# A change to a kernel

A Trainium2 kernel in Tile. Each change is traced through the code before it is run; then its result is given, and at the end why.

## The inputs

From the reference program:

~~~python
kernel_name = 'mk_recurrent_d2_jaxref_r8_d9c046'
~~~

The reference program's inputs, by name, type and shape:

~~~text
L0_attn_x: float32 [4, 1024, 128]
L0_attn_Wq: float32 [128, 128]
L0_attn_bq: float32 [128]
L0_attn_Wk: float32 [128, 128]
L0_attn_bk: float32 [128]
L0_attn_Wv: float32 [128, 128]
L0_attn_bv: float32 [128]
L0_attn_Wo: float32 [128, 128]
L0_attn_bo: float32 [128]
L0_attn_rel_table: float32 [255, 8]
L0_ffn_gate_w: float32 [128, 8]
L0_ffn_gate_b: float32 [8]
L0_ffn_expert_w: float32 [8, 128, 128]
L0_ffn_expert_b: float32 [8, 128]
L1_attn_Wq: float32 [128, 128]
L1_attn_Wk: float32 [128, 128]
L1_attn_Wv: float32 [128, 128]
L1_attn_Wo: float32 [128, 128]
L1_attn_lq1: float32 [8]
L1_attn_lk1: float32 [8]
L1_attn_lq2: float32 [8]
L1_attn_lk2: float32 [8]
L1_ffn_router_w: float32 [8, 128]
L1_ffn_w1: float32 [8, 256, 128]
L1_ffn_b1: float32 [8, 256]
L1_ffn_w2: float32 [8, 128, 256]
L1_ffn_b2: float32 [8, 128]
~~~

## The kernel

This version passes the check below. Parts that the changes do not touch are left out, as marked.

~~~python
import math
from contextlib import ExitStack
import concourse.bass as bass
import concourse.tile as tile
from concourse import mybir
from concourse._compat import with_exitstack
from concourse.masks import make_identity
F32 = mybir.dt.float32
BF16 = mybir.dt.bfloat16
I32 = mybir.dt.int32
AF = mybir.ActivationFunctionType
ALU = mybir.AluOpType
AX = mybir.AxisListType
P = 128
NB = 4
NT = 8
S = NT * P
NH = 16
HD = 8
HG = 4
NG = NH // HG
NQ = 4
NE = 8
FF = 256
EPS = 1e-5
LAMBDA_INIT = 0.8 - 0.6 * math.exp(-0.3 * 6)
FMAX = 3.4028234663852886e38
# ... lines 28 to 30 left out
BW = 3 * P
NS = 72
NR = 75
VW = P + NE
QP = 5
@with_exitstack
def tile_two_layers(ctx: ExitStack, tc: tile.TileContext, a: dict, out: bass.AP):
    nc = tc.nc
    keep = ctx.enter_context(tc.tile_pool(name="keep", bufs=1))
    kept = ctx.enter_context(tc.tile_pool(name="kept", bufs=1, space=bass.MemoryType.DRAM))
    x1d = [kept.tile([P, NT, P], F32, tag=f"x1d{b}", name=f"x1d{b}") for b in range(NB)]
    g1d = [kept.tile([P, NT, P], F32, tag=f"g1d{b}", name=f"g1d{b}") for b in range(NB)]
# ... lines 43 to 49 left out
def both_layers(ctx, tc, a, out, x1d, g1d, flag):
    nc = tc.nc
    const = ctx.enter_context(tc.tile_pool(name="const", bufs=1))
    one = ctx.enter_context(tc.tile_pool(name="one", bufs=1))
    two = ctx.enter_context(tc.tile_pool(name="two", bufs=2))
    three = ctx.enter_context(tc.tile_pool(name="three", bufs=3))
    four = ctx.enter_context(tc.tile_pool(name="four", bufs=4))
# ... lines 57 to 61 left out
    ps_o = ctx.enter_context(tc.tile_pool(name="ps_o", bufs=1, space=bass.MemoryType.PSUM))
    ps_m = ctx.enter_context(tc.tile_pool(name="ps_m", bufs=1, space=bass.MemoryType.PSUM))
    def bank():
        return ps_m.tile([P, 512], F32, tag="bank", name="bank")
    def small(shape, tag, dtype=F32):
        return two.tile(shape, dtype, tag=tag, name=tag)
    def big(name, shape=(P, NT, P), dtype=F32):
        return four.tile(list(shape), dtype, tag="big", name=name)
    def over(t, shape):
        return t.unsqueeze(2).to_broadcast(shape)
    ident = const.tile([P, P], F32, tag="ident", name="ident")
    make_identity(nc, ident)
    identb = const.tile([P, P], BF16, tag="identb", name="identb")
# ... lines 75 to 81 stand in the diff
            part = srcs[k : k + 4]
            ps = bank()
            for m, src in enumerate(part):
                nc.tensor.transpose(ps[:, m * P : (m + 1) * P], src, ident)
            (nc.scalar.copy if act else nc.vector.tensor_copy)(
                dst[:, k : k + len(part), :],
                ps[:, : len(part) * P].rearrange("p (m f) -> p m f", f=P),
            )
    def column(name):
        return load([P, 1], name, a[name].rearrange("(p o) -> p o", o=1))
    def spread(name, n):
# ... lines 93 to 98 stand in the diff
        for m, w in enumerate(("Wq", "Wk", "Wv", "Wo")):
            nc.sync.dma_start(nat[:, m, :], a[pre + w])
        wt = const.tile([P, 4, P], F32, tag=pre + "wt", name=pre + "wt")
        transposed(wt, [nat[:, m, :] for m in range(4)])
# ... lines 103 to 118 stand in the diff
    order = const.tile([P, NE], F32, tag="order", name="order")
    nc.gpsimd.iota(
        order,
        pattern=[[1, NE]],
        base=-NE,
        channel_multiplier=0,
        allow_small_or_imprecise_dtypes=True,
    )
    def triangle(tag, pattern, channel):
        wide = one.tile([P, P], F32, tag="wide", name="wide")
# ... lines 129 to 131 left out
            in_=wide,
            compare_op=ALU.is_ge,
            fill=MASK,
            base=0,
            pattern=[[pattern, P]],
            channel_multiplier=channel,
        )
        t = const.tile([P, P], BF16, tag=tag, name=tag)
        nc.vector.tensor_copy(t, wide)
# ... lines 141 to 155 stand in the diff
    fs = const.tile([NS, 256], BF16, tag="fs", name="fs")
    def position_table():
        flip = const.tile([P, P], F32, tag="flip", name="flip")
        nc.gpsimd.memset(flip, 0.0)
        nc.gpsimd.affine_select(
            out=flip,
            in_=flip,
            compare_op=ALU.not_equal,
            fill=1.0,
            base=-(P - 1),
            pattern=[[1, P]],
# ... lines 167 to 175 stand in the diff
                lhsT=rep.rearrange("p h d -> p (h d)"),
                rhs=flip[:n, P - n :],
# ... lines 178 to 194 stand in the diff
    lam = const.tile([P, 1], F32, tag="lam", name="lam")
# ... lines 196 to 211 stand in the diff
        nc.tensor.transpose(ps[:, 32 : 32 + NE], rn, ident[:NE, :NE])
        nc.vector.tensor_copy(b1t, ps[:, : 2 * NE])
        nc.vector.tensor_copy(wvs[1][:, P:], ps[:, 32 : 32 + NE])
        dots = one.tile([P, 2], F32, tag="dots", name="dots")
        for k in range(2):
            prod = small([P, HD], "lprod")
            nc.vector.tensor_tensor(prod, lv[2 * k], lv[2 * k + 1], ALU.mult)
            nc.vector.tensor_reduce(dots[:, k : k + 1], prod, AX.X, ALU.add)
        ex = one.tile([P, 2], F32, tag="lexp", name="lexp")
        nc.scalar.activation(ex, dots, AF.Exp)
        nc.vector.tensor_tensor(lam, ex[:, 0:1], ex[:, 1:2], ALU.subtract)
        nc.vector.tensor_scalar(lam, lam, LAMBDA_INIT, None, ALU.add)
    stacks = []
    for m in range(2):
        pair = []
        for side in "lr":
            t = const.tile([NR, HG, S], BF16, tag=f"ks{side}{m}", name=f"ks{side}{m}")
            pair.append(t)
        stacks.append(pair)
    pos_tiles = []
    for m in range(2):
        t = const.tile([P, HG, GW], F32, tag=f"pos{m}", name=f"pos{m}")
        pos_tiles.append(t)
    skews = []
    for m in range(3):
        t = dconst.tile([P, HG, GW], F32, tag=f"skew{m}", name=f"skew{m}")
        skews.append(t)
    o_ps = ps_o.tile([P, 512], F32, tag="o", name="o")
    nc.vector.memset(o_ps, 0.0)
    turns = {"ks": 0, "pos": 0, "skew": 0}
    todo, urgent, searches, taken = {}, {}, {}, set()
    clock = [None]
    def after(n, f):
        if clock[0] is None or n == 0:
            f()
# ... lines 247 to 259 stand in the diff
    class Sequence:
        def __init__(self, layer, b):
            self.layer, self.b, self.projected = layer, b, {}
    class Step:
        def __init__(self, q, g, t):
            self.q, self.g, self.t = q, g, t
# ... lines 266 to 272 stand in the diff
        if q.layer == 0 and q.b == 0:
            q.x = x0
            return
        q.x = big("x")
        nc.sync.dma_start(q.x, source(q))
    def source(q):
# ... lines 279 to 305 stand in the diff
        half = range(4 * k, 4 * k + 4)
        transposed(q.xnT[:, 4 * k : 4 * k + 4, :], [q.xn[:, n, :] for n in half])
    def project(q, which, k):
        wt = layers[q.layer]
        flat = q.xnT.rearrange("p n t -> p (n t)")
        if k == 0:
            dsts = [big("QT" if which == 0 else "KT", (P, S))]
            if q.layer == 0 and which == 1:
                dsts.append(big("KR", (P, S)))
            q.projected[which] = dsts
        dsts = q.projected[which]
        cols = slice(k * 512, (k + 1) * 512)
        ps = bank()
        nc.tensor.matmul(ps, lhsT=wt[:, which, :], rhs=flat[:, cols], start=True, stop=True)
        if which == 0 and q.layer == 0:
            nc.vector.tensor_scalar(dsts[0][:, cols], ps, bq, HD**-0.5, ALU.add, ALU.mult)
        elif which == 0:
            nc.vector.tensor_scalar(dsts[0][:, cols], ps, HD**-0.5, None, ALU.mult)
        elif q.layer == 0:
            nc.vector.tensor_scalar(dsts[0][:, cols], ps, bias_l, None, ALU.add)
            nc.vector.tensor_scalar(dsts[1][:, cols], ps, bias_r, None, ALU.add)
        else:
            nc.vector.tensor_copy(dsts[0][:, cols], ps)
    def values_of(q, blocks):
# ... lines 330 to 335 left out
        ps = bank()
# ... lines 337 to 344 left out
        for m, k in enumerate(blocks):
            part = ps[:, m * VW : m * VW + P].rearrange("p (h d) -> p h d", h=n)
            dst = q.va[:, k, :, 1:]
            if q.layer == 0:
                bias = bv.rearrange("p (h d) -> p h d", h=n)
                nc.vector.tensor_tensor(dst, part, bias, ALU.add)
            else:
                nc.vector.tensor_copy(dst, part)
        raw = ps[:, : len(blocks) * VW].rearrange("p (m w) -> p m w", w=VW)[:, :, P:]
        dst = q.lg[:, blocks[0] : blocks[-1] + 1, :]
        if q.layer == 0:
            full = [P, len(blocks), NE]
            nc.vector.tensor_tensor(dst, raw, gate_b.unsqueeze(1).to_broadcast(full), ALU.add)
        else:
            nc.vector.tensor_copy(dst, raw)
    def sizes(q, which, x):
        nc.vector.tensor_tensor_reduce(
            out=big("squares", (P, S)),
            in0=x,
            in1=x,
            scale=1.0,
            scalar=0.0,
            op0=ALU.mult,
# ... lines 368 to 374 stand in the diff
        else:
            q.kd = [
                dram.tile([NH * 3 * HD, S], BF16, tag=f"kd{m}", name=f"kd{m}")
                for m in range(len(q.projected[1]))
# ... lines 379 to 408 stand in the diff
        nc.vector.tensor_reduce(mx, lg, AX.X, ALU.max)
        at = small(full, tag + "at")
        nc.vector.tensor_tensor(at, lg, over(mx, full), ALU.is_equal)
        orders = order.unsqueeze(1).to_broadcast(full)
        nc.vector.tensor_tensor(at, at, orders, ALU.mult)
        first = small([P, NT], tag + "first")
        nc.vector.tensor_reduce(first, at, AX.X, ALU.min)
        hot = small(full, tag + "hot")
        nc.vector.tensor_tensor(hot, orders, over(first, full), ALU.is_equal)
        return mx, hot
    def route(q):
        full = [P, NT, NE]
        lg = q.lg
        if q.layer == 0:
            _, q.w = first_max(lg, "r1")
            return
        m1, hot1 = first_max(lg, "r1")
        after(1, lambda: second_expert(q, m1, hot1))
    def second_expert(q, m1, hot1):
        full = [P, NT, NE]
        lg = q.lg
        rest = small(full, "rest8")
        nc.vector.tensor_scalar(rest, hot1, -1.0, 1.0, ALU.mult, ALU.add)
# ... lines 432 to 438 left out
    def expert_weight(q, hot1, hot2, p2):
        full = [P, NT, NE]
# ... lines 441 to 451 left out
        ps = bank()
# ... lines 453 to 458 left out
        ps = bank()
# ... lines 460 to 471 left out
    def experts0(q, n, k):
        ps = bank()
# ... lines 474 to 480 left out
        part = two.tile([P, 4, P], F32, tag="part", name="part")
# ... lines 482 to 487 left out
        def add():
            nc.gpsimd.tensor_tensor(part[:, 0:2], part[:, 0:2], part[:, 2:4], ALU.add)
            for m in range(2):
                nc.gpsimd.tensor_tensor(q.g[:, n, :], q.g[:, n, :], part[:, m], ALU.add)
        after(1, add)
    def expert_tables():
        w1t = pos_tiles[0].rearrange("p h (c f) -> p (h c) f", f=P)
        w2t = pos_tiles[1].rearrange("p h (c f) -> p (h c) f", f=P)
        nc.sync.dma_start(w1t, w1d)
        nc.sync.dma_start(w2t, w2d)
        return w1t, w2t
    def hidden(q, half, e):
        w1t, _ = q.tables
        ps = ps_t.tile([P, 2, 512], F32, tag="st", name="hid_ps")
# ... lines 502 to 510 left out
        for c in range(2):
            nc.scalar.activation(
                h[:, c, :], ps[:, c, :], AF.Gelu, bias=b1t[:, 2 * e + c : 2 * e + c + 1]
            )
        q.hid[half, e] = h
    def experts1(q, half, e):
        _, w2t = q.tables
        h = q.hid.pop((half, e))
        ps = bank()
# ... lines 520 to 526 left out
                    stop=(c == 1),
                )
        part = two.tile([P, 4, P], F32, tag="part", name="part")
        nc.vector.tensor_tensor(
            part,
            ps.rearrange("p (m f) -> p m f", f=P),
            q.w[:, 4 * half : 4 * half + 4, e : e + 1].to_broadcast([P, 4, P]),
            ALU.mult,
        )
# ... lines 536 to 559 stand in the diff
        if k == 0:
            st.pos[m] = two.tile([P, HG, BW], F32, tag="rows", name="rows")
        rows = st.pos[m]
        ps = bank()
        for j in range(2):
            nc.tensor.matmul(
                ps[:, j * 256 : (j + 1) * 256],
                lhsT=st.qs[:NS, 2 * k + j, m * P : (m + 1) * P],
                rhs=fs,
# ... lines 569 to 571 left out
        nc.scalar.copy(
            rows[:, 2 * k : 2 * k + 2, 0:256], ps.rearrange("p (m v) -> p m v", v=256)
# ... lines 574 to 577 left out
        st.pos[m] = (skew, rows)
        after(
            1,
            lambda: nc.gpsimd.tensor_copy(
                rows[:, :, 256:], rows[:, :, 255:256].to_broadcast([P, HG, P])
# ... lines 583 to 585 left out
    def position_keys(st, m):
        i = 2 * st.t + m
        skew, rows = st.pos[m]
        pos = turn("pos", pos_tiles)
        at, c0, n = (0, P, 2 * P) if i == 0 else (P, 0, 2 * P) if i == NT - 1 else (0, 0, BW)
# ... lines 591 to 604 left out
        st.pos[m] = pos
    def score_jobs(st):
        q = st.q
        jobs = []
        for m in range(2):
# ... lines 610 to 612 left out
            if q.layer == 0:
                lo = first_key(i)
                left, right = list(range(lo)), list(range(lo + 3, NT))
                extra = left.pop() if left else right.pop(0)
# ... lines 617 to 621 left out
            first = min(n, 4)
# ... lines 623 to 634 left out
    def score(ps, st, m, j, keys, lo, hi, stop=True):
# ... lines 636 to 642 left out
    def near0(st, m, j, lo, extra):
# ... lines 644 to 646 left out
        ps = ps_s.tile([P, 512], F32, tag="s", name="s")
        score(ps[:, :BW], st, m, j, left, lo, lo + 3)
        score(ps[:, BW:], st, m, j, left if extra < lo else right, extra, extra + 1)
        nc.vector.tensor_tensor_reduce(
# ... lines 651 to 653 left out
            scale=1.0,
# ... lines 655 to 659 left out
    def far0(st, m, j, runs):
        ps = ps_s.tile([P, 512], F32, tag="s", name="s")
        at = 0
# ... lines 663 to 672 left out
        ps = ps_s.tile([P, 512], F32, tag="s", name="s")
# ... lines 674 to 698 left out
    def lower(st, m, j):
        i = 2 * st.t + m
        lo = (max(i - 1, 0) - first_key(i)) * P
        hi = (min(i + 2, NT) - first_key(i)) * P
        cols = st.sp[m][:, j * BW + lo : j * BW + hi]
        nc.scalar.activation(cols, cols, AF.Identity, bias=st.nm[:, m, j : j + 1])
    def split_maxima(st):
        st.m3 = four.tile([P, 2, 3, HG], BF16, tag="m3", name="m3")
        rest = four.tile([P, 2, HG], F32, tag="mrest", name="mrest")
        src = st.nm
        for y in range(3):
            nc.vector.tensor_copy(st.m3[:, :, y, :], src)
            if y < 2:
                nc.vector.tensor_tensor(rest, src, st.m3[:, :, y, :], ALU.subtract)
                src = rest
    def spread_maxima(st):
        ps = bank()
# ... lines 716 to 726 left out
    def turned_scores(st, jb):
        q, t = st.q, st.t
        keys = q.ks[st.g]
        ps = ps_t.tile([P, HG, 2 * P], F32, tag="st", name="st")
        skip = P if q.layer and jb == 2 * t + 1 else 0
        def direct(j, side, lo, hi, stop=True):
# ... lines 733 to 739 left out
        for j in range(HG):
# ... lines 741 to 761 left out
            else:
                for m in range(2):
                    if abs(away[m]) <= 1:
                        at = j * BW + (jb - first_key(2 * t + m)) * P
# ... lines 766 to 770 left out
        eT = three.tile([P, HG, 2 * P], F32, tag="eT", name="eT")
        nc.scalar.activation(eT[:, :, skip:], ps[:, :, skip:], AF.Exp)
        return eT, skip
    def weigh(st, jb, eT, skip):
        q = st.q
        for j in range(HG):
            h = st.g * HG + j
            va = q.va[:, jb, h if q.layer == 0 else h // 2, :]
            nc.tensor.matmul(
                o_ps[32 * j : 32 * j + va.shape[-1], skip : 2 * P],
                lhsT=va,
                rhs=eT[:, j, skip:],
                start=(jb == st.blocks[0]),
                stop=(jb == st.blocks[-1]),
                tile_position=(0, 32 * j),
            )
    def take_sums(st):
        st.os = two.tile([P, 2 * P], F32, tag="os", name="os")
        nc.vector.tensor_copy(st.os, o_ps[:, : 2 * P])
    def finish_step(st):
# ... lines 791 to 797 stand in the diff
            )
        rows = ps[:, : 2 * P].rearrange("p (m j w) -> p m j w", m=2, w=32)
        rinv = small([P, 2, HG], "rinv")
        nc.vector.reciprocal(rinv, rows[:, :, :, 0])
        o = q.o[:, 2 * t : 2 * t + 2, g * 32 : (g + 1) * 32]
        if q.layer == 0:
            nc.vector.tensor_tensor(
                o.rearrange("p m (j d) -> p m j d", d=HD),
                rows[:, :, :, 1 : 1 + HD],
                rinv.unsqueeze(3).to_broadcast([P, 2, HG, HD]),
                ALU.mult,
            )
            return
        second = rinv.rearrange("p m (h two) -> p m h two", two=2)[:, :, :, 1]
        nc.vector.tensor_scalar(second, second, lam, None, ALU.mult)
        both = small([P, 2, HG, 2 * HD], "both")
        nc.vector.tensor_tensor(
            both,
            rows[:, :, :, 1 : 1 + 2 * HD],
            rinv.unsqueeze(3).to_broadcast([P, 2, HG, 2 * HD]),
            ALU.mult,
        )
        halves = both.rearrange("p m (h two) d -> p m h two d", two=2)
        def first_less_second():
            for m in range(2):
                nc.gpsimd.tensor_tensor(
                    o[:, m].rearrange("p (h d) -> p h d", d=2 * HD),
                    halves[:, m, :, 0, :],
                    halves[:, m, :, 1, :],
                    ALU.subtract,
                )
        after(1, first_less_second)
    def norm_heads(q):
        rows = q.o.rearrange("p i (h d) -> p (i h) d", d=2 * HD)
        n = NT * NH // 2
        full = [P, n, 2 * HD]
# ... lines 834 to 849 stand in the diff
            q.xr = big("xr")
            nc.sync.dma_start(q.xr, source(q))
        half = range(4 * k, 4 * k + 4)
        transposed(q.oT[:, 4 * k : 4 * k + 4, :], [q.o[:, n, :] for n in half])
    def output(q, k):
        ps = bank()
        for m in range(4):
            nc.tensor.matmul(
                ps[:, m * P : (m + 1) * P],
                lhsT=q.oT[:, 4 * k + m, :],
                rhs=layers[q.layer][:, 3, :],
# ... lines 861 to 863 left out
        half = slice(4 * k, 4 * k + 4)
        s = two.tile([P, 4, P], F32, tag="part", name="s_sb")
        part = ps.rearrange("p (m f) -> p m f", f=P)
        if q.layer == 0:
            nc.vector.tensor_tensor(s, part, bo.unsqueeze(1).to_broadcast([P, 4, P]), ALU.add)
        else:
            nc.vector.tensor_tensor(s, part, q.g[:, half, :], ALU.mult)
        def residual():
            if q.layer == 0:
                nc.gpsimd.tensor_tensor(s, s, q.g[:, half, :], ALU.mult)
            nc.gpsimd.tensor_tensor(s, s, q.xr[:, half, :], ALU.add)
        def store():
            if q.layer == 0:
                nc.sync.dma_start(x1d[q.b][:, half, :], s)
            else:
                to = out[q.b, k * 512 : (k + 1) * 512, :]
                nc.sync.dma_start(to.rearrange("(n p) d -> p n d", p=P), s)
        after(1, residual)
        after(3, store)
    seqs = [Sequence(layer, b) for layer in range(2) for b in range(NB)]
    steps, begin, slots = [], [], []
    for q in seqs:
        q.ks, q.hid = {}, {}
        q.first = len(slots)
        for g in range(NG):
            for t in range(NQ):
                st = Step(q, g, t)
                steps.append(st)
                begin.append(len(slots))
                slots += [(st, jb) for jb in st.blocks]
        q.last = len(slots)
    early = []
    def at(slot, f, where=None):
        slot = math.floor(slot)
        if slot < 0:
            early.append((slot, len(early), f))
# ... lines 900 to 906 stand in the diff
        st = steps[n]
        jobs = score_jobs(st)
        times = []
        for k in reversed(range(len(jobs))):
            due = min(due - 1 / RATE[st.q.layer], begin[n] - LEAD[st.q.layer])
            times.append(due)
        job_slots.append((n, jobs, times[::-1]))
    for n, jobs, times in reversed(job_slots):
        st = steps[n]
        q = st.q
        first = times[0]
# ... lines 918 to 924 stand in the diff
                for k in range(2):
                    s = math.floor(need) - 12 + 2 * k
                    at(s, lambda st=st, m=m, k=k: position_rows(st, m, k))
                    taken.add(s)
                at(need - 4, lambda st=st, m=m: position_keys(st, m))
        for f, s in zip(jobs, times):
            at(s, f, searches)
        cut = 2 * HG if q.layer == 0 else st.searches
        for m, end in ((0, times[cut - 1]), (1, times[-1])):
            at(end + 1, lambda st=st, m=m: maxima(st, m))
            if q.layer == 0:
                for j in range(HG):
                    at(end + 1 + j, lambda st=st, m=m, j=j: lower(st, m, j))
# ... lines 938 to 944 stand in the diff
        for which in range(2):
            work += [(lambda w=which, k=k: project(q, w, k), True) for k in range(2)]
            work.append((lambda w=which: split(q, w), False))
        for blocks in (range(0, 3), range(3, 6), range(6, 8)):
            work.append((lambda blocks=blocks: values_of(q, blocks), True))
        return work
    def gates(q):
        work = [(lambda: route(q), False)]
        work += [(lambda k=k: turn_route(q, k), True) for k in range(2)]
        work += [(lambda k=k: expert_bias(q, k), True) for k in range(2)]
        if q.layer == 0:
            work += [
                (lambda n=n, k=k: experts0(q, n, k), True) for n in range(NT) for k in range(2)
            ]
        else:
            for half in range(2):
                for e0 in range(0, NE, 4):
                    some = range(e0, e0 + 4)
                    work.append((lambda h=half, s=some: [hidden(q, h, e) for e in s], False))
                    work += [(lambda h=half, e=e: experts1(q, h, e), True) for e in some]
        return work + [(lambda: gate(q), False)]
    def spread_over(lo, hi, work):
# ... lines 967 to 1001 stand in the diff
            work = prepare(seqs[k + 1])
# ... lines 1003 to 1018 stand in the diff
        last = None
        s = 0
        while s < len(slots) or any(k >= s for k in todo) or last:
            clock[0] = s
            ready = None
            if s < len(slots):
                st, jb = slots[s]
                ready = (st, jb, *turned_scores(st, jb))
            search = searches.get(s, [])
            half = (len(search) + 1) // 2
            for f in search[:half] + urgent.get(s, []):
                f()
            if last:
                weigh(*last)
                st, jb = last[:2]
                if jb == st.blocks[-1]:
                    take_sums(st)
                    urgent.setdefault(s + 1, []).append(lambda st=st: finish_step(st))
            last = ready
            for f in search[half:] + todo.get(s, []):
# ... lines 1039 to 1041 left out
    ps = bank()
# ... lines 1043 to 1047 left out
def guarded_layer1(ctx, tc, a, out, x1d, g1d):
    nc = tc.nc
    one = ctx.enter_context(tc.tile_pool(name="g_one", bufs=1))
    two = ctx.enter_context(tc.tile_pool(name="g_two", bufs=2))
    three = ctx.enter_context(tc.tile_pool(name="g_three", bufs=3))
    ps_sc = ctx.enter_context(tc.tile_pool(name="g_sc", bufs=2, space=bass.MemoryType.PSUM))
    ps_1 = ctx.enter_context(tc.tile_pool(name="g_1", bufs=3, space=bass.MemoryType.PSUM))
    ps_o = ctx.enter_context(tc.tile_pool(name="g_o", bufs=1, space=bass.MemoryType.PSUM))
    def bank():
        return ps_1.tile([P, 512], F32, tag="g_bank", name="g_bank")
    def keep(shape, tag):
        return one.tile(shape, F32, tag="g_" + tag, name="g_" + tag)
    def pair(shape, tag):
        return two.tile(shape, F32, tag="g_" + tag, name="g_" + tag)
    def over(t, shape):
        return t.unsqueeze(2).to_broadcast(shape)
    ident = keep([P, P], "ident")
    make_identity(nc, ident)
    eps = keep([P, 1], "eps")
    nc.vector.memset(eps, EPS)
    def transposed(dst, srcs):
        for k in range(0, len(srcs), 4):
            part = srcs[k : k + 4]
# ... lines 1071 to 1077 left out
    nat = keep([P, 4, P], "nat")
    for m, w in enumerate(("Wq", "Wk", "Wv", "Wo")):
        nc.sync.dma_start(nat[:, m, :], a["L1_attn_" + w])
    wt = keep([P, 4, P], "wt")
# ... lines 1082 to 1095 left out
    for b in range(NB):
        full = [P, NT, P]
# ... lines 1098 to 1101 left out
        mean = pair([P, NT], "mean")
        nc.vector.tensor_reduce(mean, x, AX.X, ALU.add)
        nc.vector.tensor_scalar(mean, mean, 1.0 / P, None, ALU.mult)
        xn = keep(full, "xn")
        nc.vector.tensor_tensor(xn, x, over(mean, full), ALU.subtract)
        sq = keep(full, "sq")
        nc.gpsimd.tensor_tensor(sq, xn, xn, ALU.mult)
        var = pair([P, NT], "var")
        nc.vector.tensor_reduce(var, sq, AX.X, ALU.add)
        nc.scalar.activation(var, var, AF.Sqrt, bias=eps, scale=1.0 / P)
        rstd = pair([P, NT], "rstd")
# ... lines 1113 to 1118 left out
        for m, dst in ((0, QT), (1, KT)):
            for k in range(2):
                cols = slice(k * 512, (k + 1) * 512)
# ... lines 1122 to 1141 left out
        for i in range(NT):
            n = (i + 1) * P
            rs = pair([P, NH], "rs")
            o_ps = ps_o.tile([P, 2 * P], F32, tag="g_o", name="g_o")
            for h in range(NH):
# ... lines 1147 to 1155 left out
                for k in range(0, n, 512):
                    cols = slice(k, min(k + 512, n))
# ... lines 1158 to 1175 left out
                nc.vector.tensor_tensor_reduce(
# ... lines 1177 to 1179 left out
                    scale=1.0,
# ... lines 1181 to 1216 left out
        rows = o_all.rearrange("p i h d -> p (i h) d")
        n = NT * NH // 2
        wide = [P, n, 2 * HD]
        nc.gpsimd.tensor_tensor(sq.rearrange("p i (h d) -> p (i h) d", d=2 * HD), rows, rows, ALU.mult)
        ms = pair([P, n], "ms")
        nc.vector.tensor_reduce(
            ms, sq.rearrange("p i (h d) -> p (i h) d", d=2 * HD), AX.X, ALU.add
        )
        nc.scalar.activation(ms, ms, AF.Sqrt, bias=eps, scale=1.0 / (2 * HD))
        nc.vector.reciprocal(ms, ms)
        nc.vector.tensor_scalar(ms, ms, 1.0 - LAMBDA_INIT, None, ALU.mult)
        nc.vector.tensor_tensor(rows, rows, over(ms, wide), ALU.mult)
        transposed(xnT, [o_all[:, m, :, :].rearrange("p h d -> p (h d)") for m in range(NT)])
        for k in range(2):
            ps = bank()
            for m in range(4):
                nc.tensor.matmul(
                    ps[:, m * P : (m + 1) * P],
                    lhsT=xnT[:, 4 * k + m, :],
                    rhs=wt[:, 3, :],
                    start=True,
                    stop=True,
# ... lines 1239 to 1246 stand in the diff
                out[b, k * 512 : (k + 1) * 512, :].rearrange("(n p) d -> p n d", p=P), s
            )
_INS = [
    "L0_attn_x", "L0_attn_Wq", "L0_attn_bq", "L0_attn_Wk", "L0_attn_bk", "L0_attn_Wv",
    "L0_attn_bv", "L0_attn_Wo", "L0_attn_bo", "L0_attn_rel_table", "L0_ffn_gate_w",
    "L0_ffn_gate_b", "L0_ffn_expert_w", "L0_ffn_expert_b", "L1_attn_Wq", "L1_attn_Wk",
    "L1_attn_Wv", "L1_attn_Wo", "L1_attn_lq1", "L1_attn_lk1", "L1_attn_lq2", "L1_attn_lk2",
    "L1_ffn_router_w", "L1_ffn_w1", "L1_ffn_b1", "L1_ffn_w2", "L1_ffn_b2",
]
_OUTS = [((NB, S, P), "float32")]
# ... lines 1257 to 1270 left out
    (shape, dtype), = _OUTS
# ... lines 1272 to 1278 left out
~~~

## The check

Each version is built for the chip and then run in the instruction-level simulator with its race detector on. The run must end, and the outputs must be finite and agree with the reference within bounds. A version can fail by a data race, a semaphore race, a deadlock, NaN or inf, wrong values, a read of memory that it has not written, or a refusal by the build. The simulator fills memory that was never written with NaN and refuses most reads of bytes that still belong to an earlier tile. Tile gives a tile its slot at its first write; tiles of one tag take their slots in the order in which the code first writes them, while other ready work may be reordered; a deadlock over slots is found when the kernel is built.

## Change 1, to the kernel above

~~~diff
--- before.py
+++ after.py
@@ -75,7 +75,7 @@
     nc.vector.tensor_copy(identb, ident)
     def load(shape, tag, src, pool=None):
         t = (pool or const).tile(shape, F32, tag=tag, name=tag)
-        nc.gpsimd.dma_start(t, src)
+        nc.scalar.dma_start(t, src)
         return t
     def transposed(dst, srcs, act=False):
         for k in range(0, len(srcs), 4):
@@ -93,6 +93,11 @@
         return load([P, n], name, a[name].partition_broadcast(P))
     x0 = big("x0")
     nc.sync.dma_start(x0, a["L0_attn_x"][0].rearrange("(n p) d -> p n d", p=P))
+    tables = []
+    for lo, n, at in ((127, 128, 0), (0, 127, 128)):
+        src = a["L0_attn_rel_table"][lo : lo + n, :]
+        tables.append((n, at, load([n, HD], f"rel{at}", src, one)))
+    bq, bk = column("L0_attn_bq"), column("L0_attn_bk")
     layers, wvs = [], []
     for pre in ("L0_attn_", "L1_attn_"):
         nat = two.tile([P, 4, P], F32, tag="part", name="wnat")
@@ -103,16 +108,15 @@
         layers.append(wt)
         wv = const.tile([P, VW], F32, tag=pre + "wv", name=pre + "wv")
         nc.gpsimd.tensor_copy(wv[:, :P], wt[:, 2, :])
+        nc.gpsimd.tensor_scalar(wt[:, 3, :], wt[:, 3, :], 0.5, None, ALU.mult)
         wvs.append(wv)
-    bq, bk = column("L0_attn_bq"), column("L0_attn_bk")
     bv, bo = spread("L0_attn_bv", P), spread("L0_attn_bo", P)
-    nc.gpsimd.dma_start(wvs[0][:, P:], a["L0_ffn_gate_w"])
+    nc.gpsimd.tensor_scalar(bo, bo, 0.5, None, ALU.mult)
+    nc.scalar.dma_start(wvs[0][:, P:], a["L0_ffn_gate_w"])
     gate_b = spread("L0_ffn_gate_b", NE)
     expert_w = load([P, NE, P], "expert_w", a["L0_ffn_expert_w"].rearrange("e d h -> d e h"))
     expert_b = load([NE, P], "expert_b", a["L0_ffn_expert_b"])
     b2 = load([NE, P], "b2", a["L1_ffn_b2"])
-    eps = const.tile([P, 1], F32, tag="eps", name="eps")
-    nc.vector.memset(eps, EPS)
     ones = const.tile([P, 1], F32, tag="ones", name="ones")
     nc.vector.memset(ones, 1.0)
     size = const.tile([P, 2 * NB], F32, tag="size", name="size")
@@ -141,15 +145,6 @@
         return t
     mask_q = triangle("mask_q", -1, 1)
     mask_k = triangle("mask_k", 1, -1)
-    def pieces_of(copy, engine, x, shape, pool, tag, rest):
-        src = x
-        for k in range(3):
-            piece = pool.tile(shape, BF16, tag=tag, name=f"piece{k}")
-            copy(piece, src)
-            yield piece
-            if k < 2:
-                engine.tensor_tensor(rest, src, piece, ALU.subtract)
-                src = rest
     rel = const.tile([P, 256], F32, tag="rel", name="rel")
     bias_l = const.tile([P, 1], F32, tag="bias_l", name="bias_l")
     bias_r = const.tile([P, 1], F32, tag="bias_r", name="bias_r")
@@ -167,9 +162,8 @@
             channel_multiplier=1,
         )
         ps = bank()
-        for lo, n, at in ((127, 128, 0), (0, 127, 128)):
-            nat = load([n, HD], f"rel{at}", a["L0_attn_rel_table"][lo : lo + n, :], one)
-            rep = one.tile([n, NH, HD], F32, tag="relrep", name="relrep")
+        for n, at, nat in tables:
+            rep = one.tile([n, NH, HD], F32, tag=f"relrep{at}", name="relrep")
             nc.vector.tensor_copy(rep, nat.unsqueeze(1).to_broadcast([n, NH, HD]))
             nc.tensor.matmul(
                 ps[:, at : at + n],
@@ -178,17 +172,28 @@
                 start=True,
                 stop=True,
             )
-        nc.vector.tensor_copy(rel[:, :255], ps[:, :255])
-        nc.vector.tensor_copy(rel[:, 255:256], ps[:, 254:255])
+        nc.scalar.copy(rel[:, :255], ps[:, :255])
+        nc.scalar.copy(rel[:, 255:256], ps[:, 254:255])
         nc.vector.tensor_tensor(bias_l, bk, rel[:, 0:1], ALU.add)
         nc.vector.tensor_tensor(bias_r, bk, rel[:, 254:255], ALU.add)
-        diff = one.tile([HD, 256], F32, tag="diff", name="diff")
-        nc.vector.tensor_scalar(diff, rel[:HD, :], rel[:HD, 0:1], None, ALU.subtract)
-        rest = one.tile([HD, 256], F32, tag="diff_rest", name="diff_rest")
-        for y, piece in enumerate(pieces_of(nc.vector.tensor_copy, nc.vector, diff, [HD, 256], three, "fpiece", rest)):
-            for s in range(3):
-                r = (3 * s + y) * HD
-                nc.sync.dma_start(fs[r : r + HD, :], piece)
+    def position_pieces():
+        own = one.tile([NS, 3], F32, tag="own", name="own")
+        nc.vector.tensor_reduce(
+            own, ident[:NS, :NS].rearrange("p (s y d) -> p y s d", s=3, y=3), AX.XY, ALU.add
+        )
+        diff = one.tile([NS, 256], F32, tag="diff", name="diff")
+        nc.vector.tensor_scalar(diff, rel[:NS, :], rel[:NS, 0:1], None, ALU.subtract)
+        for y in range(3):
+            piece = three.tile([NS, 256], BF16, tag="fpiece", name="fpiece")
+            nc.vector.tensor_copy(piece, diff)
+            if y < 2:
+                nc.vector.tensor_tensor(diff, diff, piece, ALU.subtract)
+            if y == 0:
+                nc.vector.tensor_scalar(fs, piece, own[:, 0:1], None, ALU.mult)
+            else:
+                nc.vector.scalar_tensor_tensor(
+                    fs, piece, own[:, y : y + 1], fs, ALU.mult, ALU.add
+                )
     b1n = load([2 * NE, P], "b1n", a["L1_ffn_b1"].rearrange("e (c p) -> (e c) p", p=P), one)
     rn = load([NE, P], "rn", a["L1_ffn_router_w"], one)
     b1t = const.tile([P, 2 * NE], F32, tag="b1t", name="b1t")
@@ -196,16 +201,21 @@
     lv = [spread(f"L1_attn_{v}", HD) for v in ("lq1", "lk1", "lq2", "lk2")]
     w1d = dconst.tile([P, 2 * NE, P], F32, tag="w1d", name="w1d")
     w2d = dconst.tile([P, 2 * NE, P], F32, tag="w2d", name="w2d")
-    def expert_weights(e):
-        nat = big("w1n", (P, 4, P))
+    raw = {}
+    def load_expert(e):
+        raw[e] = nat = one.tile([P, 4, P], F32, tag="wn", name="w1n")
         nc.sync.dma_start(
             nat[:, 0:2, :], a["L1_ffn_w1"][e].rearrange("(c p) h -> p c h", p=P)
         )
         nc.sync.dma_start(nat[:, 2:4, :], a["L1_ffn_w2"][e].rearrange("h (c f) -> h c f", f=P))
-        t = big("w1t", (P, 4, P))
+    def turn_expert(e):
+        nat = raw.pop(e)
+        t = two.tile([P, 4, P], F32, tag="part", name="w1t")
         transposed(t, [nat[:, m, :] for m in range(4)])
-        nc.sync.dma_start(w1d[:, 2 * e : 2 * e + 2, :], t[:, 0:2, :])
-        nc.sync.dma_start(w2d[:, 2 * e : 2 * e + 2, :], t[:, 2:4, :])
+        def store():
+            nc.sync.dma_start(w1d[:, 2 * e : 2 * e + 2, :], t[:, 0:2, :])
+            nc.sync.dma_start(w2d[:, 2 * e : 2 * e + 2, :], t[:, 2:4, :])
+        after(1, store)
     def layer1_smalls():
         ps = bank()
         nc.tensor.transpose(ps[:, : 2 * NE], b1n, ident[: 2 * NE, : 2 * NE])
@@ -247,13 +257,16 @@
         else:
             todo.setdefault(clock[0] + n, []).append(f)
     def constant_parts():
+        row = big("row", (NR - NS, S), BF16)
+        nc.vector.memset(row, 1.0)
         for pair in stacks:
             for t in pair:
-                nc.gpsimd.memset(t[64:NR], 1.0)
+                full = [NR - NS, HG, S]
+                nc.scalar.dma_start(t[NS:NR], row.unsqueeze(1).to_broadcast(full))
         for t in pos_tiles:
             nc.gpsimd.memset(t[:, :, BW:], 0.0)
         for t in skews:
-            nc.sync.dma_start(t[:, :, 0:P], pos_tiles[0][:, :, BW:])
+            nc.scalar.dma_start(t[:, :, 0:P], pos_tiles[0][:, :, BW:])
     def turn(what, tiles):
         turns[what] += 1
         return tiles[(turns[what] - 1) % len(tiles)]
@@ -266,7 +279,7 @@
             n = NT if q.layer == 0 else 2 * t + 2
             blocks = list(range(n))
             if q.layer == 0:
-                blocks.sort(key=lambda j: not 2 * t - 1 <= j <= 2 * t + 2)
+                blocks.sort(key=lambda j: (j not in (2 * t, 2 * t + 1), abs(2 * j - 4 * t - 1) > 3))
             self.blocks = blocks
             self.pos, self.sp, self.mx = {}, {}, None
     def load_x(q):
@@ -279,27 +292,43 @@
         if q.layer == 0:
             return a["L0_attn_x"][q.b].rearrange("(n p) d -> p n d", p=P)
         return x1d[q.b]
-    def layernorm(q):
+    def inverse_root(r, v, n):
+        pool, shape = nc.gpsimd, list(v.shape)
+        pool.tensor_scalar(v, v, 1.0 / n, EPS, ALU.mult, ALU.add)
+        n = shape[1]
+        finite = one.tile([P, 64], F32, tag="finite", name="finite")[:, :n]
+        pool.tensor_scalar(finite, v, FMAX, None, ALU.is_le)
+        pool.tensor_scalar(v, v, FMAX, None, ALU.min)
+        half = one.tile([P, 64], I32, tag="halved", name="halved")[:, :n]
+        t = one.tile([P, 64], F32, tag="newton", name="newton")[:, :n]
+        def guess():
+            nc.vector.tensor_scalar(half, v.bitcast(I32), 1, None, ALU.logical_shift_right)
+            nc.vector.tensor_scalar(
+                r.bitcast(I32), half, -1.0, float(0x5F3759DF), ALU.mult, ALU.add
+            )
+        def refine():
+            for _ in range(3):
+                pool.tensor_tensor(t, r, r, ALU.mult)
+                pool.tensor_tensor(t, t, v, ALU.mult)
+                pool.tensor_scalar(t, t, -0.5, 1.5, ALU.mult, ALU.add)
+                pool.tensor_tensor(r, r, t, ALU.mult)
+            pool.tensor_tensor(r, r, finite, ALU.mult)
+        after(1, guess)
+        after(2, refine)
+    def layernorm(q, square=nc.gpsimd):
         x, full = q.x, [P, NT, P]
-        mean, var, std, rstd = (small([P, NT], t) for t in ("mean", "var", "std", "rstd"))
+        mean, var, rstd = (small([P, NT], t) for t in ("mean", "var", "rstd"))
         q.xn = xn = big("xn")
+        sq = big("sq")
         def centre():
             nc.vector.tensor_scalar(mean, mean, 1.0 / P, None, ALU.mult)
             nc.vector.tensor_tensor(xn, x, over(mean, full), ALU.subtract)
-        def spread_of():
-            sq = big("sq")
-            nc.gpsimd.tensor_tensor(sq, xn, xn, ALU.mult)
-            after(3, lambda: nc.vector.tensor_reduce(var, sq, AX.X, ALU.add))
-        def root():
-            nc.scalar.activation(std, var, AF.Sqrt, bias=eps, scale=1.0 / P)
-        def scale():
-            nc.vector.reciprocal(rstd, std)
-            nc.vector.tensor_tensor(xn, xn, over(rstd, full), ALU.mult)
         nc.vector.tensor_reduce(mean, x, AX.X, ALU.add)
         after(1, centre)
-        after(2, spread_of)
-        after(7, root)
-        after(8, scale)
+        after(2, lambda: square.tensor_tensor(sq, xn, xn, ALU.mult))
+        after(5, lambda: nc.vector.tensor_reduce(var, sq, AX.X, ALU.add))
+        after(6, lambda: inverse_root(rstd, var, P))
+        after(10, lambda: nc.vector.tensor_tensor(xn, xn, over(rstd, full), ALU.mult))
     def transpose_xn(q, k):
         if k == 0:
             q.xnT = two.tile([P, NT, P], F32, tag="xnT", name="xnT")
@@ -368,7 +397,7 @@
             op1=ALU.add,
             accum_out=size[:, 2 * q.b + which : 2 * q.b + which + 1],
         )
-    def split(q, which, copy=nc.gpsimd.tensor_copy, engine=nc.gpsimd):
+    def split(q, which, engines=((nc.gpsimd.tensor_copy, nc.gpsimd),) * 2, width=S):
         if which == 0:
             q.qd = dram.tile([NH * QP * HD, S], BF16, tag="qd", name="qd")
             work = [(q.projected[0][0], q.qd, QP)]
@@ -379,30 +408,32 @@
             ]
             work = [(x, d, 3) for x, d in zip(q.projected[1], q.kd)]
         slot = 0
-        for x, d, n in work:
+        for (x, d, n), (copy, engine) in zip(work, engines):
             if q.layer == 1:
                 after(slot, lambda x=x: sizes(q, which, x))
             view = d.rearrange("(h y d) t -> h y d t", y=n, d=HD)
-            state = {"src": x, "rest": None}
-            def piece(y, x=x, view=view, n=n, state=state):
-                t = four.tile([P, S], BF16, tag="piece", name=f"piece{y}")
-                copy(t, state["src"])
-                state["piece"] = t
-                def store():
-                    for at in range(y, n, 3):
-                        nc.sync.dma_start(view[:, at], t)
-                after(2, store)
-            def remainder(x=x, state=state):
-                if state["rest"] is None:
-                    state["rest"] = big("rest", (P, S))
-                engine.tensor_tensor(state["rest"], state["src"], state["piece"], ALU.subtract)
-                state["src"] = state["rest"]
-            for y in range(3):
-                after(slot, lambda y=y, f=piece: f(y))
-                slot += 1
-                if y < 2:
-                    after(slot, remainder)
+            for lo in range(0, S, width):
+                cols = slice(lo, lo + width)
+                state = {"src": x[:, cols]}
+                def piece(y, view=view[..., cols], n=n, state=state, copy=copy):
+                    t = four.tile([P, S], BF16, tag="piece", name=f"piece{y}")
+                    state["piece"] = t = t[:, :width]
+                    copy(t, state["src"])
+                    def store():
+                        for at in range(y, n, 3):
+                            nc.sync.dma_start(view[:, at], t)
+                    after(2, store)
+                def remainder(state=state, engine=engine):
+                    if "rest" not in state:
+                        state["rest"] = big("rest", (P, S))[:, :width]
+                    engine.tensor_tensor(state["rest"], state["src"], state["piece"], ALU.subtract)
+                    state["src"] = state["rest"]
+                for y in range(3):
+                    after(slot, lambda y=y, f=piece: f(y))
                     slot += 1
+                    if y < 2:
+                        after(slot, remainder)
+                        slot += 1
     def first_max(lg, tag):
         full = [P, NT, NE]
         mx = small([P, NT], tag + "mx")
@@ -536,24 +567,31 @@
         acc = q.g[:, 4 * half : 4 * half + 4, :]
         after(1, lambda: nc.gpsimd.tensor_tensor(acc, acc, part, ALU.add))
     def gate(q):
-        nc.scalar.activation(q.g, q.g, AF.Silu)
+        t = big("tanh")
+        nc.scalar.activation(t, q.g, AF.Tanh, scale=0.5)
+        after(1, lambda: nc.gpsimd.tensor_tensor(t, t, q.g, ALU.mult))
+        after(2, lambda: nc.gpsimd.tensor_tensor(q.g, q.g, t, ALU.add))
         if q.layer == 1:
-            after(3, lambda: nc.sync.dma_start(g1d[q.b], q.g))
+            after(5, lambda: nc.sync.dma_start(g1d[q.b], q.g))
     def load_keys(q, g):
         q.ks[g] = turn("ks", stacks)
+        n = 0
         for t, d in zip(q.ks[g], q.kd):
             view = d.rearrange("(h r) t -> r h t", r=3 * HD)[:, g * HG : (g + 1) * HG, :]
             for s in range(3):
-                nc.sync.dma_start(t[24 * s : 24 * s + 24], view)
+                after(n, lambda t=t, s=s, v=view: nc.sync.dma_start(t[24 * s : 24 * s + 24], v))
+                n += 1
     def load_queries(st):
         q, g, t = st.q, st.g, st.t
         st.qs = six.tile([NR, HG, 2 * P], BF16, tag="qs", name="qs")
         view = q.qd.rearrange("(h r) t -> r h t", r=QP * HD)
-        for s in range(3):
+        def rows(s):
             nc.sync.dma_start(
                 st.qs[24 * s : 24 * s + 24],
                 view[8 * s : 8 * s + 24, g * HG : (g + 1) * HG, t * 2 * P : (t + 1) * 2 * P],
             )
+        for s in range(3):
+            after(s, lambda s=s: rows(s))
     def first_key(i):
         return min(max(i - 1, 0), NT - 3)
     def position_rows(st, m, k):
@@ -791,7 +829,7 @@
         q, g, t = st.q, st.g, st.t
         if g == 0 and t == 0:
             q.o = two.tile([P, NT, P], F32, tag="o_tok", name="o_tok")
-        ps = bank()
+        ps = o_ps[:, 2 * P :]
         for m in range(2):
             nc.tensor.transpose(
                 ps[:, m * P : (m + 1) * P], st.os[:, m * P : (m + 1) * P], ident
@@ -834,16 +872,11 @@
         sq = big("sq1", full)
         nc.gpsimd.tensor_tensor(sq, rows, rows, ALU.mult)
         ms = small([P, n], "ms")
-        def scale():
-            nc.vector.reciprocal(ms, ms)
-            nc.vector.tensor_scalar(ms, ms, 1.0 - LAMBDA_INIT, None, ALU.mult)
-            nc.vector.tensor_tensor(rows, rows, over(ms, full), ALU.mult)
-        after(1, lambda: nc.vector.tensor_reduce(ms, sq, AX.X, ALU.add))
-        after(
-            2,
-            lambda: nc.scalar.activation(ms, ms, AF.Sqrt, bias=eps, scale=1.0 / (2 * HD)),
-        )
-        after(3, scale)
+        rms = small([P, n], "rms")
+        after(2, lambda: nc.vector.tensor_reduce(ms, sq, AX.X, ALU.add))
+        after(3, lambda: inverse_root(rms, ms, 2 * HD))
+        after(6, lambda: nc.gpsimd.tensor_scalar(rms, rms, 1.0 - LAMBDA_INIT, None, ALU.mult))
+        after(7, lambda: nc.vector.tensor_tensor(rows, rows, over(rms, full), ALU.mult))
     def turn_o(q, k):
         if k == 0:
             q.oT = big("oT")
@@ -900,7 +933,7 @@
         else:
             (todo if where is None else where).setdefault(slot, []).append(f)
     LEAD = {0: 5, 1: 7}
-    RATE = {0: 2.0, 1: 2.4}
+    RATE = {0: 2.0, 1: 2.0}
     due = float(len(slots))
     job_slots = []
     for n in reversed(range(len(steps))):
@@ -918,7 +951,7 @@
         if st.t == 0:
             free = begin[n - NQ] + 1 if n >= 2 * NQ else -len(slots)
             at(max(first - 14, free), lambda st=st: load_keys(st.q, st.g))
-        at(first - 16, lambda st=st: load_queries(st))
+        at(first - (16 if q.layer else 18), lambda st=st: load_queries(st))
         if q.layer == 0:
             for m in range(2):
                 need = times[8 * m]
@@ -938,7 +971,7 @@
         at(times[-1] + 1, lambda st=st: split_maxima(st))
         s = math.floor(times[-1]) + 3
         at(s, lambda st=st: spread_maxima(st), urgent)
-        taken |= {s, begin[n] + len(st.blocks) + 1}
+        taken.add(s)
     def prepare(q):
         work = [(lambda: load_x(q), False), (lambda: layernorm(q), False)]
         work += [(lambda k=k: transpose_xn(q, k), True) for k in range(2)]
@@ -967,35 +1000,41 @@
         free = [s for s in range(lo, hi) if s not in taken]
         n = sum(uses for _, uses in work)
         k = 0
+        places = []
         for f, uses in work:
             s = free[min(len(free) * k // n, len(free) - 1)]
             at(s, f)
+            places.append(s)
             if uses:
                 taken.add(s)
                 k += 1
+        return places
+    load_x(seqs[0])
+    position_table()
+    layernorm(seqs[0], nc.vector)
     first = prepare(seqs[0])
-    for f, _ in first[:4]:
+    for f, _ in first[2:6]:
         f()
-    position_table()
-    for f, _ in first[4:9]:
+    on_two = (nc.scalar.copy, nc.vector)
+    split(seqs[0], 0, (on_two,), S // 2)
+    for f, _ in first[7:9]:
         f()
-    split(seqs[0], 1, nc.scalar.copy, nc.vector)
+    position_pieces()
     constant_parts()
+    split(seqs[0], 1, ((nc.gpsimd.tensor_copy, nc.gpsimd), on_two))
     for f, _ in first[10:]:
         f()
-    for f, _ in gates(seqs[0])[:-1]:
-        at(-1, f)
-    tables = []
+    big_tables = []
     for k, q in enumerate(seqs):
         if q.layer == 1:
             if q.b == 0:
-                at(q.first, lambda: tables.append(expert_tables()))
-            at(q.first + 1, lambda q=q: setattr(q, "tables", tables[0]))
+                at(q.first, lambda: big_tables.append(expert_tables()))
+            at(q.first + 1, lambda q=q: setattr(q, "tables", big_tables[0]))
         if q.layer:
             at(q.last + 3, lambda q=q: norm_heads(q))
         tail = [(lambda q=q, m=m: turn_o(q, m), True) for m in range(2)]
         tail += [(lambda q=q, m=m: output(q, m), True) for m in range(2)]
-        spread_over(q.last + (7 if q.layer else 4), q.last + (14 if q.layer else 24), tail)
+        spread_over(q.last + (11 if q.layer else 4), q.last + (20 if q.layer else 24), tail)
     for k, q in enumerate(seqs):
         if k + 1 < len(seqs):
             start, gap = (24, 40) if q.layer == 0 else (14, 28)
@@ -1003,16 +1042,17 @@
             at(q.first + start, work[0][0])
             at(q.first + start + 3, work[1][0])
             spread_over(q.first + start + 12, q.last - gap, work[2:])
-        if k:
-            work = gates(q)
-            at(q.first + 2, work[0][0])
-            spread_over(q.first + 4 + 4 * q.layer, q.last - 4, work[1:-1])
-            at(q.last - 1, work[-1][0])
-        else:
-            at(q.first + 40, lambda q=q: gate(q))
-            for e in range(NE):
-                at(-1, lambda e=e: expert_weights(e))
-            at(-1, layer1_smalls)
+        work = gates(q)
+        at(q.first + 2, work[0][0])
+        spread_over(q.first + 4 + 4 * q.layer, q.last - 4, work[1:-1])
+        at(q.last - 1, work[-1][0])
+        if 1 <= k < NB:
+            some = range(3 * k - 3, min(3 * k, NE))
+            extra = [(lambda e=e: turn_expert(e), True) for e in some]
+            if k == 3:
+                extra.append((layer1_smalls, True))
+            for s, e in zip(spread_over(q.first + 20, q.last, extra), some):
+                at(s - 5, lambda e=e: load_expert(e))
     for _, _, f in sorted(early, key=lambda x: x[:2]):
         f()
     with tc.manual_schedule():
@@ -1239,8 +1279,8 @@
                 )
             half = slice(4 * k, 4 * k + 4)
             s = pair([P, 4, P], "s")
-            nc.vector.tensor_tensor(
-                s, ps.rearrange("p (m f) -> p m f", f=P), g[:, half, :], ALU.mult
+            nc.vector.scalar_tensor_tensor(
+                s, ps.rearrange("p (m f) -> p m f", f=P), 0.5, g[:, half, :], ALU.mult, ALU.mult
             )
             nc.gpsimd.tensor_tensor(s, s, x[:, half, :], ALU.add)
             nc.sync.dma_start(
~~~

### Trace

1. The hunks in the diff's order.
   - `load` and the `wvs[0]` gate load: queue moves to `nc.scalar`.
   - `tables`, `bq`, `bk` move up.
   - `wt[:, 3, :]` and `bo` are halved; `eps` goes.
   - `pieces_of` goes; `position_pieces` builds `fs` (72 rows) from `rel`.
   - `load_expert`/`turn_expert`: tags `wn`, `part`, DRAM `w1d`, `w2d`.
   - `constant_parts`: a `big` tile `row` feeds rows 72 to 74 of the stacks.
   - Block sort key; `inverse_root` (tags `finite`, `halved`, `newton`); `layernorm` delays.
   - `split` by width and engine; `gate` by tanh (`big`).
   - `load_keys`/`load_queries` staggered; `finish_step` uses `o_ps[:, 2 * P :]`.
   - `norm_heads` delays; `RATE[1]` becomes 2.0; `taken` shrinks; `spread_over` returns places.
   - Prologue reordered; gates, expert turning and `layer1_smalls` move into the slots.
   - The guarded path multiplies by 0.5.

2. Halving. `t = tanh(g/2)`, then `g + g*t` equals 2·silu(g). Layer 0 forms `(o Wo/2 + bo/2) * 2 silu`. Layer 1 has `wt[:, 3, :]` halved, and the guarded path, with its own unscaled `wt`, has the factor 0.5. Closed.

3. `position_pieces`. Row `(3s+y)*8+d` of `ident[:72,:72]`, viewed `p y s d` and summed over XY, gives 1 in column y only. `rel` row p holds table column p mod 8, so each row of `fs` gets its own piece. All operands start at partition 0 in SBUF. Closed.

4. `row`. Three partitions are memset, then DMAed to `t[72:75]` with a repeated source, which the Trainium skill allows (only a destination must not repeat). Rows 0 to 71 come from `load_keys`. Closed.

5. `inverse_root`. GpSimd touches only SBUF. The shift on int32 views keeps raw bits. The next op converts int32 to fp32, so the guess loses low bits, and three Newton steps repair that. For heads, n = 64 fits `[P, 64]`. In `norm_heads`, the inverse is at +3, guess +4, refine +5, factor +6, multiply +7; the tail now starts at `q.last + 11`, after `q.last + 3 + 7`. Closed.

6. `layernorm` in the slots. It runs at `q.first + start + 3`, and its last multiply is `after(10, ...)`, so at `start + 13`. `spread_over(q.first + start + 12, ...)` puts `transpose_xn(q, 0)` on `free[0]`. Does that come first? The old scale was at `start + 11`. Now, where slot `start + 12` is free, the transpose reads centred, unscaled `xn`. At slot `start + 13` it would still precede the multiply, since `at` appended it earlier. Only both slots being taken would avoid it.
   For layer 0, if 16 jobs stand at half-slot spacing and the layer-1 jobs do not push `due` earlier, `times` run from begin−12.5 to begin−5. Position rows then take residues 7, 1, 3, 5 modulo 8 and `spread_maxima` takes 6. On that spacing slot 36 (residue 4) is free, so wrong values would follow for the first four row blocks. The job count lies in left-out lines, so this is likely rather than certain.

7. `finish_step` in `o_ps`. At slot s the last `weigh` and `take_sums` are traced. At s+1 the urgent list puts `finish_step` before `weigh(*last)` of the next step. A transpose's clearing of the bank's bits therefore meets no open group, and the next group opens with `start=True`. Columns 256 to 511 keep their data. Closed.

8. `split`. `zip(work, engines)` pairs 1 or 2 entries. With width 512, two passes cover columns 0 to 511 and 512 to 1023, and only the written part of each `piece` is stored. Closures bind `view`, `state`, `copy` and `engine` by default arguments. Closed.

9. `layer1_smalls`. It holds the only printed write of the router columns: `nc.vector.tensor_copy(wvs[1][:, P:], ps[:, 32 : 32 + NE])`. The copy `wv[:, :P]` fills the other 128 columns, and the `nc.scalar` DMA fills `wvs[0]` only. Formerly `at(-1, layer1_smalls)` ran it before slot 0. Now it is appended for `k == 3` as the last of three items in `spread_over(q.first + 20, q.last, extra)`.
   Who reads those columns first? `prepare(seqs[4])` is placed in the same k = 3 trip, over `[q.first + 36, q.last - 40)`. Its `values_of` evacuates `ps` columns `P:` of each VW = 136 group into `q.lg`, the layer-1 router logits. The matmul operand lines are left out, but those logits need the router weights, for which `wvs[1]` is the 136-wide operand.

10. Slots by hand for k = 3, relative to `q.first`, length 128, free residues 0, 2, 4 on step 6's spacing.
    - The tail of sequence 2 takes 4, 8, 12, 18.
    - `prepare` has 19 free slots in 36..87 and nine users, at indices 0, 2, ..., 16: slots 36, 42, 48, 52, 58, 64, 68, 74, 80. On that spacing the three `values_of` are at 68, 74, 80.
    - Gates take 20 of the 32 slots left in 4..123.
    - Left from 20 up: 20, 28, 34, 50, 66, 76, 88, 96, 100, 108, 116, 122, 124, which is 13. The three extras take indices 0, 4, 8: slots 20, 66 and 100.
    So `layer1_smalls` is traced at 100, after all reads at 68 to 80. A shift in `taken` moves these by a few slots. The item still sits two thirds along a range ending at 128, while the first `values_of` sits two thirds along 36..87.

11. Could the dependency tracker reverse that? The tracker sees a read first and a write later, so it orders the write after the read. No earlier printed instruction writes those bytes of `const`. The matmul for sequence 4 reads eight columns of never-written SBUF.

12. Expert turning. For k = 1 the experts are 0 to 2, for k = 2 they are 3 to 5, for k = 3 they are 6 and 7. Loads come five slots ahead, and `expert_tables` reads `w1d` at sequence 4's first slot. With the turn at 66 and the store at 67, this closes.

13. `RATE[1] = 2.0` changes when layer-1 jobs start. Their count is in left-out lines, so nothing is concluded.

14. Ranking. The read of `wvs[1][:, P:]` before its only writer should hold for any plausible pattern of taken slots, and it comes during sequence 3. The early transpose of step 6 would give finite wrong values, visible only in the final comparison. The forecast is a read of never-written memory; its NaN would otherwise pass through the router into layer 1.

Verdict before the run: it reads memory that it has not written, or goes out of bounds (chance of passing: 6 in 100).

### Result

The version read memory that it had not written, or went out of bounds.

~~~text
RuntimeError: Attempt to read data for sbuf tensor L1_attn_wv_147 (id: 19) accessed memory that's partially uninitialized
~~~

## Trying a fix

Steps 9 to 11 found it: `L1_attn_wv_147` is `wvs[1]`, its router columns unwritten when `values_of` reads. `layer1_smalls` must be traced before sequence 4's preparation, so it moves to `k == 1`. Step 6's early transpose is mended too: the layernorm multiply returns to `start + 11`.

~~~diff
--- before.py
+++ after.py
@@ -327,7 +327,7 @@
         after(1, centre)
         after(2, lambda: square.tensor_tensor(sq, xn, xn, ALU.mult))
-        after(5, lambda: nc.vector.tensor_reduce(var, sq, AX.X, ALU.add))
-        after(6, lambda: inverse_root(rstd, var, P))
-        after(10, lambda: nc.vector.tensor_tensor(xn, xn, over(rstd, full), ALU.mult))
+        after(4, lambda: nc.vector.tensor_reduce(var, sq, AX.X, ALU.add))
+        after(5, lambda: inverse_root(rstd, var, P))
+        after(8, lambda: nc.vector.tensor_tensor(xn, xn, over(rstd, full), ALU.mult))
     def transpose_xn(q, k):
         if k == 0:
@@ -1050,5 +1050,5 @@
             some = range(3 * k - 3, min(3 * k, NE))
             extra = [(lambda e=e: turn_expert(e), True) for e in some]
-            if k == 3:
+            if k == 1:
                 extra.append((layer1_smalls, True))
             for s, e in zip(spread_over(q.first + 20, q.last, extra), some):
~~~

Sequence 1 now writes the router columns, two sequences before their read. Reduce, inverse, guess, refine and multiply take delays 4 to 8, ending before the first possible transpose at `start + 12`. Four extras for `k == 1` narrow the gaps between expert turns, but by step 10's pattern they stay above the five slots that the single `wn` slot needs. The effects of `RATE[1]` and of left-out lines remain the main risk; a pass is more likely than not. Chance of passing: 66 in 100.

The patched version passed the check.

The run confirms that the router columns are written before they are read. It tried both hunks together, so it does not prove that the layernorm delays were needed; the patched version was not run on a chip. The patch cures the fault by tracing the write earlier. It gives up one slot of the three between the squares and their sum. `k == 2` would also precede the reads in sequence 3, and a later start of `prepare`'s `spread_over` would also part the multiply from the transpose.

## Why change 1 failed

The bytes of a matmul operand must be written before they are read; the rule comes from the message and the check. A read traced first also makes the later write wait for it. Formerly `at(-1, layer1_smalls)` placed the write before slot 0. A chip would be harmed too: the router logits of sequence 4 would use whatever those columns held (not run).

The trace in hindsight. The cause was right. Steps 9 to 11 decided it; on the trace's own spacing the recount gives 19 free slots and nine users for `prepare`, with the reads at 68, 74 and 80. Step 10 is false in its later counts. Position rows are placed only under `if q.layer == 0:`, and the last layer-0 step begins at slot 120, so on the trace's own spacing the last rows stand at 95, 97, 99 and 101. From 103 on they no longer take the odd slots, so more than 32 slots are left for the gates and more than 13 for the extras, and the third extra falls past 100, at about 113 to 115. The second extra moves too, to about 88, so the turn at 66 and the store at 67 in step 12 are also wrong, though its conclusion holds, since the store still comes before slot 128. The order of read and write is unchanged. Step 10 also rests on an assumed 16 jobs per layer-0 step and on layer-1 jobs that do not push `due` earlier, step 9 on left-out matmul operands; the message confirms the tensor, not the slots. Step 6's second fault is not settled by the runs: in the failing version `after(10, ...)` falls at `start + 13` while the transpose may stand at `start + 12`, but that run stopped at the unwritten read. The patched version does not have it, since its multiply is at `start + 11`.

To carry over. When a one-time setup job moves from before a slot loop into a slot, compute its slot and that of the first reader of each tile part it alone writes, including work prepared ahead for the next sequence.
